# A change to a kernel

A Trainium2 kernel in raw Bass. Each change is traced through the code before it is run; then its result is given, and at the end why.

## The inputs

From the reference program:

~~~python
kernel_name = 'mk_gnn_ffn_d1_gnn_r8_b64d75'
~~~

The reference program's inputs, by name, type and shape:

~~~text
x: float32 [12500, 256]
src: int32 [200000]
dst: int32 [200000]
L0_gnn_W1: float32 [256, 256]
L0_gnn_b1: float32 [256]
L0_gnn_W2: float32 [256, 256]
L0_gnn_b2: float32 [256]
L0_gnn_eps: float32 []
L0_gnn_gamma: float32 [256]
L0_gnn_beta: float32 [256]
L0_ffn_gamma: float32 [256]
L0_ffn_beta: float32 [256]
L0_ffn_Wr: float32 [256, 8]
L0_ffn_br: float32 [8]
L0_ffn_W1: float32 [8, 256, 512]
L0_ffn_b1: float32 [8, 512]
L0_ffn_W2: float32 [8, 512, 256]
L0_ffn_b2: float32 [8, 256]
~~~

## The kernel

This version passes the check below. Parts that the changes do not touch are left out, as marked.

~~~python
from contextlib import ExitStack
import concourse.bass as bass
from concourse import mybir
F32, F16, I32, U32 = mybir.dt.float32, mybir.dt.float16, mybir.dt.int32, mybir.dt.uint32
ACT, ALU = mybir.ActivationFunctionType, mybir.AluOpType
AX_X = mybir.AxisListType.X
P = 128
D, KD = 256, 2
H, KH, E = 512, 4, 8
WPS = 4
STEPS = 25
WINDOWS = WPS * STEPS
ROWS = WINDOWS * P
EDGES = 200000
TILES = -(-EDGES // P)
TC = 13
TPAD = TC * P
NOWHERE = ROWS
U = 8
G = 4
TCOLS = TILES + U + 1
EPS = 1e-5
WSCALE = 64.0
CH = 10
CHUNKS = WINDOWS // CH
XB = 4
ZN = 8
RSQRT_SEED = float(0x5F3759DF)
def take(eng, sem, n=1):
    eng.wait_ge(sem, n)
    eng.sem_inc(sem, -n)
def done(eng, ins, sem):
    ins.then_inc(sem, 1)
    take(eng, sem)
# ... lines 35 to 40 left out
    for _ in range(3):
        done(dve, dve.tensor_tensor(a, y, y, ALU.mult), chain)
        done(dve, dve.tensor_tensor(a, a, hv, ALU.mult), chain)
        done(dve, dve.scalar_tensor_tensor(out=y, in0=a, scalar=1.5, in1=y, op0=ALU.add, op1=ALU.mult), chain)
def gnn_moe_kernel(nc, x, src_cols, dst_cols, dst_rows, gW1, gb1, gW2, gb2, geps, ggamma, gbeta,
                   fgamma, fbeta, fWr, fbr, fW1, fb1, fW2, fb2, out):
    table = nc.dram_tensor("normed_rows", (ROWS, 2 * D), F16, kind="Internal").ap()
    with ExitStack() as ctx:
        def sb(name, shape, dt=F32):
            return ctx.enter_context(nc.sbuf_tensor(name, shape, dt))
        def sem(name):
            return ctx.enter_context(nc.semaphore(name))
        psum = ctx.enter_context(nc.psum_tensor("psum", [P, 8, 512], F32))
# ... lines 54 to 58 left out
        nb_row = sb("nb_row", [1, 128], I32)
# ... lines 60 to 64 left out
        zeros16 = sb("zeros16", [P, 512], F16)
# ... lines 66 to 75 left out
        chain = sem("chain")
        const_in = sem("const_in")
        edges_in = sem("edges_in")
        with ExitStack() as first:
            def fsb(name, shape, dt=F32):
                return first.enter_context(nc.sbuf_tensor(name, shape, dt))
# ... lines 82 to 102 left out
            x_in = [first.enter_context(nc.semaphore(f"x_in{u}")) for u in range(XB)]
            pair_out = [first.enter_context(nc.semaphore(f"pair_out{s}")) for s in range(2)]
            x_free, stats_ready, high_ready, pair_ready = (
                first.enter_context(nc.semaphore(n)) for n in ("x_free", "stats_ready", "high_ready", "pair_ready"))
            h_free, pool_const, pool_chain = (
                first.enter_context(nc.semaphore(n)) for n in ("h_free", "pool_const", "pool_chain"))
            ends_ready, ends_turned, cols_ready, cols_turned = (
                first.enter_context(nc.semaphore(n)) for n in ("ends_ready", "ends_turned", "cols_ready", "cols_turned"))
            ident_ready = first.enter_context(nc.semaphore("ident_ready"))
            act_chain = first.enter_context(nc.semaphore("act_chain0"))
# ... lines 113 to 251 left out
            def _(pe):
                take(pe, ident_ready)
                take(pe, ends_ready)
                for n in range(2):
                    ins = pe.transpose(psum[0:WINDOWS, 0, n * P:(n + 1) * P], ends[:, n, :], ident[:])
                ins.then_inc(ends_turned, 1)
                take(pe, cols_ready)
                for n, col in enumerate((lo_k, nt_k)):
                    ins = pe.transpose(psum[0:1, 1, n * P:n * P + WINDOWS], col[0:WINDOWS, :],
                                       ident[0:WINDOWS, 0:WINDOWS])
                ins.then_inc(cols_turned, 1)
# ... lines 263 to 295 left out
        prime = sb("prime", [1, 2, 16])
        def agg(b):
            return psum[:, b, :]
        def f1(c):
            return psum[:, 2 + c % 2, :]
        def f2(tb):
            return psum[:, 4 + tb % 2, 0:D]
        mA, mB = psum[:, 6, :], psum[:, 7, :]
# ... lines 304 to 308 left out
        S = {n: sem(n) for n in names}
# ... lines 310 to 316 left out
        block = ctx.enter_context(nc.Block())
        def steps(eng, first_step, body, ffn_only):
            first_step()
            with eng.Fori(0, (STEPS - 3) // 2) as j:
                for u in range(2):
                    body(2 * j + 1 + u, u, False)
            body(STEPS - 2, 0, False)
            body(STEPS - 1, 1, True)
            ffn_only()
        @block.gpsimd
        def _(pool):
            pool.wait_ge(edges_in, 48)
            n_rounds = pool.value_load(rounds[0:1, 1:2], min_val=1, max_val=1 << 20)
# ... lines 330 to 334 left out
            with pool.Fori(0, n_rounds):
                for g in range(G):
# ... lines 337 to 346 left out
                    for j in range(U):
                        pool.indirect_dma_start(
                            ring[:, (g * U + j) * 2 * D:(g * U + j + 1) * 2 * D], None, table,
                            bass.IndirectOffsetOnAxis(ap=idx_now[:, g, j:j + 1], axis=0)).then_inc(landed[g], 16)
                    pool.reg_add(tile, tile, U)
                    pool.reg_add(left, left, -1)
        @block.sync
        def _(sp):
            n_rounds = sp.value_load(rounds[0:1, 1:2], min_val=1, max_val=1 << 20)
            with sp.Fori(0, n_rounds) as n:
                for g in range(G):
                    sp.wait_ge(landed[g], (n + 1) * (16 * U))
                    take(sp, S["onehot_ready"])
                    sp.sem_inc(S["batch_ready"], 1)
        @block.tensor
        def _(pe):
            place = pe.alloc_register("place")
            pe.reg_mov(place, 0)
            def sum_edges(k, bank):
                nb = pe.value_load(nb_row[0:1, bass.ds(k, 1)], min_val=1, max_val=1 << 20)
                pe.matmul(agg(bank), zeros16[:, 0:P], zeros16[:], start=True, stop=False)
                with pe.Fori(0, nb):
                    take(pe, S["batch_ready"])
                    at = pe.snap(place, min_val=0, max_val=(G - 1) * U * P)
                    row = pe.snap(at * (2 * D // P))
# ... lines 372 to 374 left out
                    ins.then_inc(S["batch_used"], 1)
                    pe.reg_add(place, place, U * P)
                    pe.reg_alu(place, place, G * U * P - 1, ALU.bitwise_and)
                pe.matmul(agg(bank)[:, 0:ZN], zeros16[:, 0:P], zeros16[:, 0:ZN], start=False, stop=True)\
                  .then_inc(S["agg_ready"], 1)
            def turn_z(p, bank, free):
                take(pe, S["z_ready"], 1 if p == 0 else 2)
                take(pe, free)
                for k in range(KD):
                    for i in range(2):
                        ins = pe.transpose(bank[:, k * D + i * P:k * D + (i + 1) * P],
                                           z[:, 2 * p + i, k * P:(k + 1) * P], ident[:])
                done(pe, ins, S["pe_chain"])
                pe.sem_inc(S["to_act"], 1)
                pe.sem_inc(S["z_free"], 1)
            def gnn1(p, bank, free):
                take(pe, S["zT_ready"])
                take(pe, free)
                for j in range(KD):
                    for k in range(KD):
                        ins = pe.matmul(bank[:, j * D:(j + 1) * D], gW1s[:, k, j * P:(j + 1) * P], zT[:, k, :],
                                        start=(k == 0), stop=(k == KD - 1))
                ins.then_inc(S["to_act"], 1)
            def gnn2(p, bank, free):
                take(pe, S["aT_ready"])
                take(pe, free)
                for i in range(2):
                    for k in range(KD):
                        ins = pe.matmul(bank[:, i * D:(i + 1) * D], aT[p][:, k, i * P:(i + 1) * P], gW2s[:, k, :],
                                        start=(k == 0), stop=(k == KD - 1))
                ins.then_inc(S["to_dve"], 1)
            def turn_x(p, bank, free):
                if p == 0:
                    take(pe, S["xn_ready"])
                take(pe, free)
                for k in range(KD):
                    for i in range(2):
                        ins = pe.transpose(bank[:, k * D + i * P:k * D + (i + 1) * P],
                                           r[:, 2 * p + i, k * P:(k + 1) * P], ident[:])
                ins.then_inc(S["to_act"], 1)
            def route(s):
                take(pe, S["xT_for_pe"], 2)
                take(pe, S["mA_free"])
                for i in range(WPS):
                    for k in range(KD):
                        ins = pe.matmul(mA[:, i * E:(i + 1) * E], xT32[:, k, i * P:(i + 1) * P], fWrs[:, k, :],
                                        start=(k == 0), stop=(k == KD - 1))
                ins.then_inc(S["to_dve"], 1)
            def turn_w(s):
                take(pe, S["wf_ready"])
                take(pe, S["mB_free"])
                for i in range(WPS):
                    ins = pe.transpose(mB[0:E, i * P:(i + 1) * P], wf[s][:, i, :], ident[:])
                ins.then_inc(S["to_dve"], 1)
            def out_bias(p, bank, free):
                if p == 0:
                    take(pe, S["wfT_ready"])
                take(pe, free)
                for i in range(2):
                    ins = pe.matmul(bank[:, i * D:(i + 1) * D], wfT[:, (2 * p + i) * P:(2 * p + i + 1) * P], b2s[:],
                                    start=True, stop=True)
                ins.then_inc(S["to_dve"], 1)
            def expert_in(e, c, s):
                if e == 0 and c == 0:
                    take(pe, S["xlo_ready"], 2)
                take(pe, S["f1_free"])
                n = 0
                for k in range(KD):
                    for w, v in ((w1hi, xThi), (w1lo, xThi), (w1hi, xTlo)):
                        ins = pe.matmul(f1(c), w[:, e, k, c * P:(c + 1) * P], v[s][:, k, :],
                                        start=(n == 0), stop=(n == 3 * KD - 1))
                        n += 1
                ins.then_inc(S["f1_ready"], 1)
            def expert_out(e, tb):
                if tb == 0:
                    take(pe, S["lo_ready"], KH)
                    pe.sem_inc(S["g_free"], KH)
                take(pe, S["f2_free"])
                cols = slice(tb * P, (tb + 1) * P)
                n = 0
# ... lines 455 to 460 left out
            def first_step():
                take(pe, S["opeps_ready"])
                pe.sem_inc(S["mA_free"], 1)
                pe.sem_inc(S["mB_free"], 1)
                sum_edges(0, 0)
                sum_edges(1, 1)
                take(pe, S["z_ready"])
                sum_edges(2, 0)
                turn_z(0, mA, S["mA_free"])
                gnn1(0, mA, S["mA_free"])
                gnn2(0, mA, S["mA_free"])
                sum_edges(3, 1)
# ... lines 473 to 476 left out
                sum_edges(5, 1)
                turn_x(0, mA, S["mA_free"])
                turn_x(1, mB, S["mB_free"])
            def body(b, s, last):
                for e in range(E + 1):
                    for c in range(KH):
                        if e < E:
                            expert_in(e, c, s)
                        if e > 0:
                            expert_out(e - 1, c)
                        if (e, c) == (0, 0):
                            route(s)
                        if (e, c) == (0, 1):
                            take(pe, S["z_ready"])
                            sum_edges(4 * b + 2, 0)
                        if (e, c) == (0, 2):
                            turn_w(s)
                        if (e, c) == (0, 3):
                            out_bias(0, mA, S["mA_free"])
                            out_bias(1, mB, S["mB_free"])
                        if (e, c) == (1, 0):
                            turn_z(0, mA, S["mA_free"])
                        if (e, c) == (1, 1):
                            gnn1(0, mA, S["mA_free"])
                        if (e, c) == (1, 2):
                            sum_edges(4 * b + 3, 1)
                        if (e, c) == (1, 3):
                            gnn2(0, mA, S["mA_free"])
                        if (e, c) == (2, 0):
                            turn_z(1, mB, S["mB_free"])
                        if (e, c) == (2, 1):
                            gnn1(1, mB, S["mB_free"])
                        if (e, c) == (2, 3):
                            gnn2(1, mB, S["mB_free"])
                        if (e, c) == (4, 0) and not last:
                            sum_edges(4 * b + 4, 0)
                        if (e, c) == (6, 0) and not last:
                            sum_edges(4 * b + 5, 1)
                        if (e, c) == (7, 0):
                            turn_x(0, mA, S["mA_free"])
                        if (e, c) == (7, 1):
                            turn_x(1, mB, S["mB_free"])
            def ffn_only():
                s = (STEPS - 1) % 2
                for e in range(E + 1):
                    for c in range(KH):
                        if e < E:
                            expert_in(e, c, s)
                        if e > 0:
                            expert_out(e - 1, c)
                        if (e, c) == (0, 0):
                            route(s)
                        if (e, c) == (0, 2):
                            turn_w(s)
                        if (e, c) == (0, 3):
                            out_bias(0, mA, S["mA_free"])
                            out_bias(1, mB, S["mB_free"])
            steps(pe, first_step, body, ffn_only)
        @block.scalar
        def _(act):
            w_pieces = [(fW1[e].rearrange("(k p) h -> p k h", p=P), KD) for e in range(E)] + \
                       [(fW2[e].rearrange("(k p) d -> p k d", p=P), KH) for e in range(E)]
            def load_x(b, s):
                act.dma_start(xw[s][:], x_step[STEPS - 1 - b]).then_inc(x_dma[s], 16)
            def norm_x(b, s, p):
                if p == 0:
                    take(act, x_dma[s], 16)
                take(act, S["hw_free"])
                for i in (2 * p, 2 * p + 1):
                    a = bass.ds(STEPS - 1 - b, 1)
                    ins = act.activation(hw[:, i, :], xw[s][:, i, :], ACT.Identity, bias=shift_step[:, i, a],
                                         scale=rstd_step[:, i, a])
                ins.then_inc(S["h_ready"], 1)
            def copy_zT(bank, free):
                take(act, S["to_act"])
                done(act, act.activation(zT[:].rearrange("p k n -> p (k n)"), bank, ACT.Identity), S["act_chain"])
                act.sem_inc(free, 1)
                act.sem_inc(S["zT_ready"], 1)
            def relu_a(p, bank, free):
                take(act, S["to_act"])
                for j in range(KD):
                    ins = act.activation(aT[p][:, j, :], bank[:, j * D:(j + 1) * D], ACT.Relu, bias=gb1s[:, j:j + 1])
                done(act, ins, S["act_chain"])
                act.sem_inc(free, 1)
                act.sem_inc(S["aT_ready"], 1)
            def copy_xT(p, s, bank, free):
                take(act, S["to_act"])
                cols = slice(2 * p * P, 2 * (p + 1) * P)
                for k in range(KD):
                    for dst in (xT32[:, k, cols], xThi[s][:, k, cols]):
                        ins = act.activation(dst, bank[:, k * D:(k + 1) * D], ACT.Identity, bias=fbs[:, k:k + 1],
                                             scale=fgs[:, k:k + 1])
                done(act, ins, S["act_chain"])
                act.sem_inc(free, 1)
                act.sem_inc(S["xT_for_dve"], 1)
                act.sem_inc(S["xT_for_pe"], 1)
            def apply(dst, v, ready):
                take(act, S["dev_ready"])
                for i in range(WPS):
                    ins = act.activation(dst[:, i, :], v[:, i, :], ACT.Identity, bias=small[:, 4, i:i + 1],
                                         scale=small[:, 3, i:i + 1])
                ins.then_inc(ready, 1)
            def gate_tanh():
                take(act, S["gap_ready"])
                act.activation(tanh[:], gap[:], ACT.Tanh, scale=0.5).then_inc(S["tanh_ready"], 1)
            def gelu(e, c):
                if c == 0:
                    take(act, S["hid_free"])
                take(act, S["f1_ready"])
                take(act, S["g_free"])
                for dst in (g32[:, c, :], hid_hi[e % 2][:, c, :]):
                    ins = act.activation(dst, f1(c), ACT.Gelu, bias=fb1s[:, e * KH + c:e * KH + c + 1],
                                         scale=1.0 / WSCALE)
                done(act, ins, S["act_chain"])
                act.sem_inc(S["f1_free"], 1)
                act.sem_inc(S["g_ready"], 1)
            def store_y(b, s):
                take(act, S["y_done"])
                act.dma_start(out_step[STEPS - 1 - b], y[s][:]).then_inc(out_dma[s], 16)
            def y_is_free(s):
                take(act, out_dma[s], 16)
                act.sem_inc(S["y_free"], 1)
# ... lines 599 to 616 left out
                act.sem_inc(S["g_free"], 4)
# ... lines 618 to 630 left out
                dst = (w1hi if n < E else w2hi)[:, n % E, :, :].rearrange("p k h -> p (k h)")
                take(act, w_dma[n % 2], 16)
                act.activation(dst, stage, ACT.Copy, scale=WSCALE).then_inc(S["w_hi"], 1)
            def body(b, s, last):
                for e in range(E + 1):
                    for c in range(KH):
                        if e < E:
                            gelu(e, c)
                        if (e, c) == (0, 0):
                            if not last:
                                take(act, S["x_free"])
                                load_x(b + 1, s)
                            norm_x(b, 1 - s, 1)
                        if (e, c) == (0, 1):
                            gate_tanh()
                        if (e, c) == (1, 0):
                            copy_zT(mA, S["mA_free"])
                        if (e, c) == (1, 1):
                            relu_a(0, mA, S["mA_free"])
                        if (e, c) == (2, 0):
                            copy_zT(mB, S["mB_free"])
                        if (e, c) == (2, 1):
                            relu_a(1, mB, S["mB_free"])
                        if (e, c) == (2, 3):
                            y_is_free(1 - s)
                        if (e, c) == (3, 1) and not last:
                            norm_x(b + 1, s, 0)
                        if (e, c) == (4, 0):
                            apply(t, r, S["applied"])
                        if (e, c) == (5, 3):
                            apply(t, y[1 - s], S["applied"])
                        if (e, c) == (6, 3):
                            apply(r, t, S["xn_ready"])
                        if (e, c) == (7, 1):
                            copy_xT(0, 1 - s, mA, S["mA_free"])
                        if (e, c) == (7, 2):
                            copy_xT(1, 1 - s, mB, S["mB_free"])
                store_y(b - 1, s)
            def ffn_only():
                s = (STEPS - 1) % 2
                for e in range(E):
                    for c in range(KH):
                        gelu(e, c)
                        if (e, c) == (0, 1):
                            gate_tanh()
                store_y(STEPS - 1, s)
                for s in range(2):
                    act.wait_ge(out_dma[s], 16)
            steps(act, first_step, body, ffn_only)
        @block.vector
        def _(dve):
            place, tile = dve.alloc_register("place"), dve.alloc_register("tile")
            dve.reg_mov(place, 0)
            def onehots(k, half):
                dve.reg_load(tile, lo_row[0:1, bass.ds(k, 1)])
                nb = dve.value_load(nb_row[0:1, bass.ds(k, 1)], min_val=1, max_val=1 << 20)
                done(dve, dve.tensor_scalar(iota_k[:, half, :], iota16[:], base[:, bass.ds(k, 1)], None, ALU.add), chain)
                with dve.Fori(0, nb):
                    take(dve, S["onehot_free"])
                    to = dve.snap(place, min_val=0, max_val=(G - 1) * U * P)
                    at = dve.snap(tile, min_val=0, max_val=TCOLS - U)
# ... lines 692 to 695 left out
                    dve.reg_add(place, place, U * P)
                    dve.reg_alu(place, place, G * U * P - 1, ALU.bitwise_and)
                    dve.reg_add(tile, tile, U)
            def add_z(i):
                if i % 2 == 0:
                    take(dve, S["h_ready"])
                    take(dve, S["z_free"])
                take(dve, S["agg_ready"])
                done(dve, dve.scalar_tensor_tensor(out=z[:, i, :], in0=hw[:, i, :], scalar=opeps[:, 0:1],
                                                   in1=agg(i % 2)[:, 0:D], op0=ALU.mult, op1=ALU.add), chain)
                dve.tensor_tensor(z[:, i, :], z[:, i, :], agg(i % 2)[:, D:2 * D], ALU.add).then_inc(S["z_ready"], 1)
            def residual(p, bank, free):
                two = slice(2 * p, 2 * p + 2)
                done(dve, dve.tensor_tensor(r[:, two, :], hw[:, two, :], gb2s[:].unsqueeze(1).broadcast_to([P, 2, D]),
                                            ALU.add), chain)
                dve.sem_inc(S["hw_free"], 1)
                take(dve, S["to_dve"])
                done(dve, dve.tensor_tensor(r[:, two, :], r[:, two, :], bank.rearrange("p (i d) -> p i d", i=2),
                                            ALU.add), chain)
                dve.sem_inc(free, 1)
            rstd, shift = small[:, 3, 0:WPS], small[:, 4, 0:WPS]
            def moments(v):
                for i in range(WPS):
                    ins = dve.bn_stats(bstats[:, i, :], v[:, i, :])
                done(dve, ins, chain)
                for i in range(WPS):
                    ins = dve.bn_aggr(bmv[:, i, :], bstats[:, i, :])
                done(dve, ins, chain)
            def deviations():
                rsqrt(dve, chain, rstd, bmv[:, :, 1], [small[:, n, 0:WPS] for n in range(3)])
                dve.scalar_tensor_tensor(out=shift, in0=bmv[:, :, 0], scalar=-1.0, in1=rstd,
                                         op0=ALU.mult, op1=ALU.mult).then_inc(S["dev_ready"], 1)
            def over_i(a):
                return a.unsqueeze(1).broadcast_to([P, WPS, D])
            def ln_gamma():
                take(dve, S["applied"])
                done(dve, dve.tensor_tensor(t[:], t[:], over_i(ggs[:]), ALU.mult), chain)
            def ln_beta():
                done(dve, dve.tensor_tensor(t[:], t[:], over_i(gbs[:]), ALU.add), chain)
            def add_x(s):
                take(dve, S["y_free"])
                done(dve, dve.scalar_tensor_tensor(out=y[s][:], in0=t[:], scalar=0.0, in1=xw[s][:], op0=ALU.max,
                                                   op1=ALU.add), chain)
                dve.sem_inc(S["x_free"], 1)
            def second_moments():
                take(dve, S["applied"])
                moments(t)
            def split_xT(p, s):
                take(dve, S["xT_for_dve"])
                cols = slice(2 * p * P, 2 * (p + 1) * P)
                dve.tensor_tensor(xTlo[s][:, :, cols], xT32[:, :, cols], xThi[s][:, :, cols], ALU.subtract)\
                   .then_inc(S["xlo_ready"], 1)
            def top_two():
# ... lines 749 to 751 left out
                dve.sem_inc(S["mA_free"], 1)
                for i in range(WPS):
                    ins = dve.max(top[:, i, :], logit[:, i, :])
                done(dve, ins, chain)
                dve.tensor_tensor(gap[:], top[:, :, 0], top[:, :, 1], ALU.subtract).then_inc(S["gap_ready"], 1)
                for i in range(WPS):
                    ins = dve.max_index(top_i[:, i, :], top[:, i, :], logit[:, i, :])
                done(dve, ins, chain)
                done(dve, dve.tensor_copy(top_f[:], top_i[:]), chain)
            def gates(s):
                take(dve, S["tanh_ready"])
                half = 0.5 / WSCALE
# ... lines 764 to 771 left out
                dve.sem_inc(S["wf_ready"], 1)
            def copy_wfT():
                take(dve, S["to_dve"])
                done(dve, dve.tensor_copy(wfT, mB[0:E, :]), chain)
                dve.sem_inc(S["mB_free"], 1)
                dve.sem_inc(S["wfT_ready"], 1)
            def start_y(p, s, bank, free):
                take(dve, S["to_dve"])
                two = slice(2 * p, 2 * p + 2)
                done(dve, dve.tensor_tensor(y[s][:, two, :], y[s][:, two, :], bank.rearrange("p (i d) -> p i d", i=2),
                                            ALU.add), chain)
                dve.sem_inc(free, 1)
            def rest_of_gelu(e, c):
                take(dve, S["g_ready"])
                dve.tensor_tensor(hid_lo[e % 2][:, c, :], g32[:, c, :], hid_hi[e % 2][:, c, :],
                                  ALU.subtract).then_inc(S["lo_ready"], 1)
            def add_y(e, tb, s):
                take(dve, S["f2_ready"])
                if tb == WPS - 1:
                    dve.sem_inc(S["hid_free"], 1)
                ins = dve.scalar_tensor_tensor(out=y[s][:, tb, :], in0=f2(tb), scalar=wf[s][:, tb, e:e + 1],
                                               in1=y[s][:, tb, :], op0=ALU.mult, op1=ALU.add)
                if (e, tb) == (E - 1, WPS - 1):
                    done(dve, ins, chain)
                    dve.sem_inc(S["f2_free"], 1)
                    dve.sem_inc(S["y_done"], 1)
                else:
                    ins.then_inc(S["f2_free"], 1)
            def first_step():
                dve.sem_inc(S["z_free"], 2)
                dve.sem_inc(S["f2_free"], 2)
# ... lines 803 to 809 left out
                for n in range(2 * E):
# ... lines 811 to 813 left out
                    dve.scalar_tensor_tensor(out=lo[:, n % E].rearrange("p k h -> p (k h)"), in0=stage, scalar=WSCALE,
                                             in1=hi[:, n % E].rearrange("p k h -> p (k h)"), op0=ALU.mult,
                                             op1=ALU.subtract).then_inc(S["stage_free"], 1)
                onehots(2, 0)
                add_z(1)
# ... lines 819 to 835 left out
                add_z(1)
                split_xT(0, 0)
                split_xT(1, 0)
            def body(b, s, last):
                for e in range(E + 1):
                    for c in range(KH):
                        if (e, c) == (0, 0):
                            onehots(4 * b + 2, 0)
                        if e < E:
                            rest_of_gelu(e, c)
                        if e > 0:
                            add_y(e - 1, c, s)
                        if (e, c) == (0, 0):
                            top_two()
                        if (e, c) == (0, 1):
                            gates(s)
                        if (e, c) == (0, 2):
                            copy_wfT()
                        if (e, c) == (0, 3):
                            start_y(0, s, mA, S["mA_free"])
                            start_y(1, s, mB, S["mB_free"])
                        if (e, c) == (1, 0):
                            add_z(2)
                        if (e, c) == (1, 1):
                            onehots(4 * b + 3, 1)
                        if (e, c) == (1, 3):
                            add_z(3)
                        if (e, c) == (2, 0):
                            residual(0, mA, S["mA_free"])
                        if (e, c) == (3, 0):
                            residual(1, mB, S["mB_free"])
                        if (e, c) == (3, 1):
                            moments(r)
                        if (e, c) == (3, 2):
                            deviations()
                        if (e, c) == (3, 3) and not last:
                            onehots(4 * b + 4, 0)
                        if (e, c) == (4, 1):
                            ln_gamma()
                        if (e, c) == (4, 2):
                            ln_beta()
                        if (e, c) == (4, 3):
                            add_x(1 - s)
                        if (e, c) == (5, 0):
                            moments(y[1 - s])
                        if (e, c) == (5, 1):
                            deviations()
                        if (e, c) == (5, 2) and not last:
                            add_z(0)
                        if (e, c) == (5, 3) and not last:
                            onehots(4 * b + 5, 1)
                        if (e, c) == (6, 0):
                            second_moments()
                        if (e, c) == (6, 1):
                            deviations()
                        if (e, c) == (7, 0) and not last:
                            add_z(1)
                        if (e, c) == (7, 2):
                            split_xT(0, 1 - s)
                        if (e, c) == (7, 3):
                            split_xT(1, 1 - s)
            def ffn_only():
                dve.sem_inc(S["onehot_ready"], G)
                s = (STEPS - 1) % 2
                for e in range(E + 1):
                    for c in range(KH):
                        if e < E:
                            rest_of_gelu(e, c)
                        if e > 0:
                            add_y(e - 1, c, s)
                        if (e, c) == (0, 0):
                            top_two()
                        if (e, c) == (0, 1):
                            gates(s)
                        if (e, c) == (0, 2):
                            copy_wfT()
                        if (e, c) == (0, 3):
                            start_y(0, s, mA, S["mA_free"])
                            start_y(1, s, mB, S["mB_free"])
            steps(dve, first_step, body, ffn_only)
def kernel(**inputs):
    import numpy as np
# ... lines 918 to 937 left out
    args = [nc.dram_tensor("in_" + n, a.shape, mybir.dt.from_np(a.dtype), kind="ExternalInput").ap()
            for n, a in arrays.items()]
    out = nc.dram_tensor("out", (ROWS, D), F32, kind="ExternalOutput").ap()
# ... lines 941 to 944 left out
~~~

## The check

Each version is built for the chip and then run in the instruction-level simulator with its race detector on. The run must end, and the outputs must be finite and agree with the reference within bounds. A version can fail by a data race, a semaphore race, a deadlock, NaN or inf, wrong values, a read of memory that it has not written, or a refusal by the build. The simulator fills memory that was never written with NaN and refuses most reads of bytes that still belong to an earlier tile. The race detector takes semaphore waits and drains, with what follows from them, as order. Queue order serves between TensorE's matmuls and transposes, except in the row-tile case below; on another engine it does not order a compute instruction's write after an earlier compute instruction's read, whatever the distance. It also counts as data races, when nothing orders them, two engines on one PSUM bank and 32-partition quadrant, reads included; two matmuls from different row tiles of one tiling mode into one bank and quadrant; and two Pool instructions in which different Q7 cores both read or both write the same 16 partitions, the cores being counted from each operand's start partition. A wait on an engine's compute instruction covers its earlier compute instructions. Most reads of SBUF or PSUM bytes last written under another tensor's name are refused, padding included.

## Change 1, to the kernel above

~~~diff
--- before.py
+++ after.py
@@ -25,6 +25,9 @@
 CHUNKS = WINDOWS // CH
 XB = 4
 ZN = 8
+LAG = 5
+NE = E * KH
+PARTS = ((12, 2), (14, 1), (16, 1), (19, 1), (22, None))
 RSQRT_SEED = float(0x5F3759DF)
 def take(eng, sem, n=1):
     eng.wait_ge(sem, n)
@@ -317,12 +320,15 @@
         block = ctx.enter_context(nc.Block())
         def steps(eng, first_step, body, ffn_only):
             first_step()
+            body(1, 0, True, False)
             with eng.Fori(0, (STEPS - 3) // 2) as j:
                 for u in range(2):
-                    body(2 * j + 1 + u, u, False)
-            body(STEPS - 2, 0, False)
-            body(STEPS - 1, 1, True)
+                    body(2 * j + 2 + u, 1 - u, False, False)
+            body(STEPS - 1, 1, False, True)
             ffn_only()
+        def second_product(n):
+            m = (n - LAG) % NE
+            return m // KH, m % KH, n < LAG
         @block.gpsimd
         def _(pool):
             pool.wait_ge(edges_in, 48)
@@ -362,10 +368,9 @@
         def _(pe):
             place = pe.alloc_register("place")
             pe.reg_mov(place, 0)
-            def sum_edges(k, bank):
-                nb = pe.value_load(nb_row[0:1, bass.ds(k, 1)], min_val=1, max_val=1 << 20)
-                pe.matmul(agg(bank), zeros16[:, 0:P], zeros16[:], start=True, stop=False)
-                with pe.Fori(0, nb):
+            left, now = pe.alloc_register("left"), pe.alloc_register("now")
+            def sum_batches(bank, n):
+                with pe.Fori(0, n):
                     take(pe, S["batch_ready"])
                     at = pe.snap(place, min_val=0, max_val=(G - 1) * U * P)
                     row = pe.snap(at * (2 * D // P))
@@ -375,10 +380,26 @@
                     ins.then_inc(S["batch_used"], 1)
                     pe.reg_add(place, place, U * P)
                     pe.reg_alu(place, place, G * U * P - 1, ALU.bitwise_and)
-                pe.matmul(agg(bank)[:, 0:ZN], zeros16[:, 0:P], zeros16[:, 0:ZN], start=False, stop=True)\
-                  .then_inc(S["agg_ready"], 1)
+            def sum_part(bank, most, first, last):
+                if first:
+                    pe.matmul(agg(bank), zeros16[:, 0:P], zeros16[:], start=True, stop=False)
+                pe.reg_alu(now, left, 1 << 20 if most is None else most, ALU.min)
+                pe.reg_alu(left, left, now, ALU.subtract)
+                n = pe.snap(now, min_val=0, max_val=1 << 20)
+                if first:
+                    sum_batches(bank, n)
+                else:
+                    with pe.If(n > 0):
+                        sum_batches(bank, n)
+                if last:
+                    pe.matmul(agg(bank)[:, 0:ZN], zeros16[:, 0:P], zeros16[:, 0:ZN], start=False, stop=True)\
+                      .then_inc(S["agg_ready"], 1)
+            def sum_edges(k, bank):
+                pe.reg_load(left, nb_row[0:1, bass.ds(k, 1)])
+                sum_part(bank, None, True, True)
             def turn_z(p, bank, free):
-                take(pe, S["z_ready"], 1 if p == 0 else 2)
+                if p == 1:
+                    take(pe, S["z_ready"], 2)
                 take(pe, free)
                 for k in range(KD):
                     for i in range(2):
@@ -446,9 +467,6 @@
                         n += 1
                 ins.then_inc(S["f1_ready"], 1)
             def expert_out(e, tb):
-                if tb == 0:
-                    take(pe, S["lo_ready"], KH)
-                    pe.sem_inc(S["g_free"], KH)
                 take(pe, S["f2_free"])
                 cols = slice(tb * P, (tb + 1) * P)
                 n = 0
@@ -466,6 +484,7 @@
                 sum_edges(1, 1)
                 take(pe, S["z_ready"])
                 sum_edges(2, 0)
+                take(pe, S["z_ready"])
                 turn_z(0, mA, S["mA_free"])
                 gnn1(0, mA, S["mA_free"])
                 gnn2(0, mA, S["mA_free"])
@@ -477,60 +496,66 @@
                 sum_edges(5, 1)
                 turn_x(0, mA, S["mA_free"])
                 turn_x(1, mB, S["mB_free"])
-            def body(b, s, last):
-                for e in range(E + 1):
-                    for c in range(KH):
-                        if e < E:
-                            expert_in(e, c, s)
-                        if e > 0:
-                            expert_out(e - 1, c)
-                        if (e, c) == (0, 0):
-                            route(s)
-                        if (e, c) == (0, 1):
-                            take(pe, S["z_ready"])
-                            sum_edges(4 * b + 2, 0)
-                        if (e, c) == (0, 2):
-                            turn_w(s)
-                        if (e, c) == (0, 3):
-                            out_bias(0, mA, S["mA_free"])
-                            out_bias(1, mB, S["mB_free"])
-                        if (e, c) == (1, 0):
-                            turn_z(0, mA, S["mA_free"])
-                        if (e, c) == (1, 1):
-                            gnn1(0, mA, S["mA_free"])
-                        if (e, c) == (1, 2):
-                            sum_edges(4 * b + 3, 1)
-                        if (e, c) == (1, 3):
-                            gnn2(0, mA, S["mA_free"])
-                        if (e, c) == (2, 0):
-                            turn_z(1, mB, S["mB_free"])
-                        if (e, c) == (2, 1):
-                            gnn1(1, mB, S["mB_free"])
-                        if (e, c) == (2, 3):
-                            gnn2(1, mB, S["mB_free"])
-                        if (e, c) == (4, 0) and not last:
-                            sum_edges(4 * b + 4, 0)
-                        if (e, c) == (6, 0) and not last:
-                            sum_edges(4 * b + 5, 1)
-                        if (e, c) == (7, 0):
-                            turn_x(0, mA, S["mA_free"])
-                        if (e, c) == (7, 1):
-                            turn_x(1, mB, S["mB_free"])
+            def experts(n, s, first):
+                if n < NE:
+                    expert_in(n // KH, n % KH, s)
+                if n % KH < 2 and not (first and n < KH):
+                    count = (1, KH - 1)[n % KH]
+                    take(pe, S["lo_ready"], count)
+                    pe.sem_inc(S["g_free"], count)
+                if not (first and n < LAG):
+                    e, tb, _ = second_product(n)
+                    expert_out(e, tb)
+            def body(b, s, first, last):
+                for n in range(NE):
+                    experts(n, s, first)
+                    if n == 0:
+                        route(s)
+                    if n == 1:
+                        take(pe, S["z_ready"])
+                        sum_edges(4 * b + 2, 0)
+                    if n == 4:
+                        turn_w(s)
+                    if n == 6:
+                        out_bias(0, mA, S["mA_free"])
+                        out_bias(1, mB, S["mB_free"])
+                    if n == 7:
+                        take(pe, S["z_ready"])
+                        sum_edges(4 * b + 3, 1)
+                    if n == 8:
+                        turn_z(0, mA, S["mA_free"])
+                    if n == 10:
+                        gnn1(0, mA, S["mA_free"])
+                    if n == 11:
+                        turn_z(1, mB, S["mB_free"])
+                    if n == 12:
+                        gnn2(0, mA, S["mA_free"])
+                    if n == 13:
+                        gnn1(1, mB, S["mB_free"])
+                    if n == 15:
+                        gnn2(1, mB, S["mB_free"])
+                    for i, (at, most) in enumerate(PARTS):
+                        if n == at and not last:
+                            if i == 0:
+                                pe.reg_load(left, nb_row[0:1, bass.ds(4 * b + 4, 1)])
+                            sum_part(0, most, i == 0, most is None)
+                    if n == 26 and not last:
+                        sum_edges(4 * b + 5, 1)
+                    if n == 28:
+                        turn_x(0, mA, S["mA_free"])
+                    if n == 29:
+                        turn_x(1, mB, S["mB_free"])
             def ffn_only():
                 s = (STEPS - 1) % 2
-                for e in range(E + 1):
-                    for c in range(KH):
-                        if e < E:
-                            expert_in(e, c, s)
-                        if e > 0:
-                            expert_out(e - 1, c)
-                        if (e, c) == (0, 0):
-                            route(s)
-                        if (e, c) == (0, 2):
-                            turn_w(s)
-                        if (e, c) == (0, 3):
-                            out_bias(0, mA, S["mA_free"])
-                            out_bias(1, mB, S["mB_free"])
+                for n in range(NE + LAG):
+                    experts(n, s, False)
+                    if n == 0:
+                        route(s)
+                    if n == 4:
+                        turn_w(s)
+                    if n == 6:
+                        out_bias(0, mA, S["mA_free"])
+                        out_bias(1, mB, S["mB_free"])
             steps(pe, first_step, body, ffn_only)
         @block.scalar
         def _(act):
@@ -631,48 +656,48 @@
                 dst = (w1hi if n < E else w2hi)[:, n % E, :, :].rearrange("p k h -> p (k h)")
                 take(act, w_dma[n % 2], 16)
                 act.activation(dst, stage, ACT.Copy, scale=WSCALE).then_inc(S["w_hi"], 1)
-            def body(b, s, last):
-                for e in range(E + 1):
-                    for c in range(KH):
-                        if e < E:
-                            gelu(e, c)
-                        if (e, c) == (0, 0):
-                            if not last:
-                                take(act, S["x_free"])
-                                load_x(b + 1, s)
-                            norm_x(b, 1 - s, 1)
-                        if (e, c) == (0, 1):
-                            gate_tanh()
-                        if (e, c) == (1, 0):
-                            copy_zT(mA, S["mA_free"])
-                        if (e, c) == (1, 1):
-                            relu_a(0, mA, S["mA_free"])
-                        if (e, c) == (2, 0):
-                            copy_zT(mB, S["mB_free"])
-                        if (e, c) == (2, 1):
-                            relu_a(1, mB, S["mB_free"])
-                        if (e, c) == (2, 3):
-                            y_is_free(1 - s)
-                        if (e, c) == (3, 1) and not last:
-                            norm_x(b + 1, s, 0)
-                        if (e, c) == (4, 0):
-                            apply(t, r, S["applied"])
-                        if (e, c) == (5, 3):
-                            apply(t, y[1 - s], S["applied"])
-                        if (e, c) == (6, 3):
-                            apply(r, t, S["xn_ready"])
-                        if (e, c) == (7, 1):
-                            copy_xT(0, 1 - s, mA, S["mA_free"])
-                        if (e, c) == (7, 2):
-                            copy_xT(1, 1 - s, mB, S["mB_free"])
-                store_y(b - 1, s)
+            def body(b, s, first, last):
+                for n in range(NE):
+                    gelu(n // KH, n % KH)
+                    if n == 0:
+                        if not last:
+                            take(act, S["x_free"])
+                            load_x(b + 1, s)
+                        norm_x(b, 1 - s, 1)
+                    if n == 2:
+                        gate_tanh()
+                    if n == 6 and not first:
+                        store_y(b - 2, 1 - s)
+                    if n == 8:
+                        copy_zT(mA, S["mA_free"])
+                    if n == 10:
+                        relu_a(0, mA, S["mA_free"])
+                    if n == 11:
+                        copy_zT(mB, S["mB_free"])
+                    if n == 13:
+                        relu_a(1, mB, S["mB_free"])
+                    if n == 14 and not last:
+                        norm_x(b + 1, s, 0)
+                    if n == 15:
+                        y_is_free(1 - s)
+                    if n == 17:
+                        apply(t, r, S["applied"])
+                    if n == 22:
+                        apply(t, y[1 - s], S["applied"])
+                    if n == 26:
+                        apply(r, t, S["xn_ready"])
+                    if n == 28:
+                        copy_xT(0, 1 - s, mA, S["mA_free"])
+                    if n == 29:
+                        copy_xT(1, 1 - s, mB, S["mB_free"])
             def ffn_only():
                 s = (STEPS - 1) % 2
-                for e in range(E):
-                    for c in range(KH):
-                        gelu(e, c)
-                        if (e, c) == (0, 1):
-                            gate_tanh()
+                for n in range(NE):
+                    gelu(n // KH, n % KH)
+                    if n == 2:
+                        gate_tanh()
+                    if n == 6:
+                        store_y(STEPS - 2, 1 - s)
                 store_y(STEPS - 1, s)
                 for s in range(2):
                     act.wait_ge(out_dma[s], 16)
@@ -681,11 +706,13 @@
         def _(dve):
             place, tile = dve.alloc_register("place"), dve.alloc_register("tile")
             dve.reg_mov(place, 0)
-            def onehots(k, half):
+            left, now = dve.alloc_register("left"), dve.alloc_register("now")
+            def open_window(k, half):
                 dve.reg_load(tile, lo_row[0:1, bass.ds(k, 1)])
-                nb = dve.value_load(nb_row[0:1, bass.ds(k, 1)], min_val=1, max_val=1 << 20)
+                dve.reg_load(left, nb_row[0:1, bass.ds(k, 1)])
                 done(dve, dve.tensor_scalar(iota_k[:, half, :], iota16[:], base[:, bass.ds(k, 1)], None, ALU.add), chain)
-                with dve.Fori(0, nb):
+            def onehot_batches(half, n):
+                with dve.Fori(0, n):
                     take(dve, S["onehot_free"])
                     to = dve.snap(place, min_val=0, max_val=(G - 1) * U * P)
                     at = dve.snap(tile, min_val=0, max_val=TCOLS - U)
@@ -696,6 +723,18 @@
                     dve.reg_add(place, place, U * P)
                     dve.reg_alu(place, place, G * U * P - 1, ALU.bitwise_and)
                     dve.reg_add(tile, tile, U)
+            def onehots_part(half, most, first):
+                dve.reg_alu(now, left, 1 << 20 if most is None else most, ALU.min)
+                dve.reg_alu(left, left, now, ALU.subtract)
+                n = dve.snap(now, min_val=0, max_val=1 << 20)
+                if first:
+                    onehot_batches(half, n)
+                else:
+                    with dve.If(n > 0):
+                        onehot_batches(half, n)
+            def onehots(k, half):
+                open_window(k, half)
+                onehots_part(half, None, True)
             def add_z(i):
                 if i % 2 == 0:
                     take(dve, S["h_ready"])
@@ -795,6 +834,9 @@
                     done(dve, ins, chain)
                     dve.sem_inc(S["f2_free"], 1)
                     dve.sem_inc(S["y_done"], 1)
+                elif e == 0 and tb < 2:
+                    done(dve, ins, chain)
+                    dve.sem_inc(S["f2_free"], 1)
                 else:
                     ins.then_inc(S["f2_free"], 1)
             def first_step():
@@ -836,82 +878,80 @@
                 add_z(1)
                 split_xT(0, 0)
                 split_xT(1, 0)
-            def body(b, s, last):
-                for e in range(E + 1):
-                    for c in range(KH):
-                        if (e, c) == (0, 0):
-                            onehots(4 * b + 2, 0)
-                        if e < E:
-                            rest_of_gelu(e, c)
-                        if e > 0:
-                            add_y(e - 1, c, s)
-                        if (e, c) == (0, 0):
-                            top_two()
-                        if (e, c) == (0, 1):
-                            gates(s)
-                        if (e, c) == (0, 2):
-                            copy_wfT()
-                        if (e, c) == (0, 3):
-                            start_y(0, s, mA, S["mA_free"])
-                            start_y(1, s, mB, S["mB_free"])
-                        if (e, c) == (1, 0):
-                            add_z(2)
-                        if (e, c) == (1, 1):
-                            onehots(4 * b + 3, 1)
-                        if (e, c) == (1, 3):
-                            add_z(3)
-                        if (e, c) == (2, 0):
-                            residual(0, mA, S["mA_free"])
-                        if (e, c) == (3, 0):
-                            residual(1, mB, S["mB_free"])
-                        if (e, c) == (3, 1):
-                            moments(r)
-                        if (e, c) == (3, 2):
-                            deviations()
-                        if (e, c) == (3, 3) and not last:
-                            onehots(4 * b + 4, 0)
-                        if (e, c) == (4, 1):
-                            ln_gamma()
-                        if (e, c) == (4, 2):
-                            ln_beta()
-                        if (e, c) == (4, 3):
-                            add_x(1 - s)
-                        if (e, c) == (5, 0):
-                            moments(y[1 - s])
-                        if (e, c) == (5, 1):
-                            deviations()
-                        if (e, c) == (5, 2) and not last:
+                onehots(6, 0)
+            def experts(n, s, first):
+                if not (first and n < LAG):
+                    e, tb, before = second_product(n)
+                    add_y(e, tb, 1 - s if before else s)
+                if n < NE:
+                    rest_of_gelu(n // KH, n % KH)
+            def body(b, s, first, last):
+                for n in range(NE):
+                    experts(n, s, first)
+                    if n == 0:
+                        top_two()
+                    if n == 2:
+                        gates(s)
+                    if n == 3:
+                        add_z(2)
+                    if n == 4:
+                        copy_wfT()
+                        onehots(4 * b + 3, 1)
+                    if n == 6:
+                        start_y(0, s, mA, S["mA_free"])
+                        start_y(1, s, mB, S["mB_free"])
+                    if n == 9:
+                        add_z(3)
+                    if n == 12:
+                        residual(0, mA, S["mA_free"])
+                    if n == 15:
+                        residual(1, mB, S["mB_free"])
+                        moments(r)
+                    if n == 16:
+                        deviations()
+                    if n == 18:
+                        ln_gamma()
+                        ln_beta()
+                    if n == 19:
+                        add_x(1 - s)
+                    if n == 20:
+                        moments(y[1 - s])
+                    if n == 21:
+                        deviations()
+                    if n == 24:
+                        second_moments()
+                    if n == 25:
+                        deviations()
+                    if n == 30:
+                        split_xT(0, 1 - s)
+                        split_xT(1, 1 - s)
+                    if not last:
+                        for i, (at, most) in enumerate(PARTS):
+                            if n == at - 2:
+                                if i == 0:
+                                    open_window(4 * b + 4, 0)
+                                onehots_part(0, most, i == 0)
+                        if n == 23:
                             add_z(0)
-                        if (e, c) == (5, 3) and not last:
                             onehots(4 * b + 5, 1)
-                        if (e, c) == (6, 0):
-                            second_moments()
-                        if (e, c) == (6, 1):
-                            deviations()
-                        if (e, c) == (7, 0) and not last:
+                        if n == 27:
                             add_z(1)
-                        if (e, c) == (7, 2):
-                            split_xT(0, 1 - s)
-                        if (e, c) == (7, 3):
-                            split_xT(1, 1 - s)
+                        if n == 29:
+                            onehots(4 * b + 6, 0)
             def ffn_only():
                 dve.sem_inc(S["onehot_ready"], G)
                 s = (STEPS - 1) % 2
-                for e in range(E + 1):
-                    for c in range(KH):
-                        if e < E:
-                            rest_of_gelu(e, c)
-                        if e > 0:
-                            add_y(e - 1, c, s)
-                        if (e, c) == (0, 0):
-                            top_two()
-                        if (e, c) == (0, 1):
-                            gates(s)
-                        if (e, c) == (0, 2):
-                            copy_wfT()
-                        if (e, c) == (0, 3):
-                            start_y(0, s, mA, S["mA_free"])
-                            start_y(1, s, mB, S["mB_free"])
+                for n in range(NE + LAG):
+                    experts(n, s, False)
+                    if n == 0:
+                        top_two()
+                    if n == 2:
+                        gates(s)
+                    if n == 4:
+                        copy_wfT()
+                    if n == 6:
+                        start_y(0, s, mA, S["mA_free"])
+                        start_y(1, s, mB, S["mB_free"])
             steps(dve, first_step, body, ffn_only)
 def kernel(**inputs):
     import numpy as np
~~~

### Trace

1. The diff, in order.
   - Constants: `LAG = 5`, `NE = 32`, `PARTS`.
   - `steps`: `body(1, 0, True, False)` is peeled, the loop runs b = 2..23, then body(24, 1), then `ffn_only`. `second_product` is new.
   - PE: `sum_edges` is split into parts with registers `left` and `now`. `turn_z(0)` loses its take of `z_ready`. The `lo_ready`/`g_free` lines move from `expert_out` to `experts`. The body and `ffn_only` schedules use n.
   - ScalarE: the body uses n, and `store_y` is delayed to n = 6 of the next body.
   - VectorE: `onehots` is split, `add_y` gains `done` for e = 0, tb < 2, and the window for 4b+6 is built at n = 29. The schedule uses n.

2. Loop and parity. j = 0 gives b = 2, s = 1 and b = 3, s = 0. j = 10 gives b = 22, s = 1 and b = 23, s = 0. Body(24, 1) follows, and `ffn_only` uses s = 0. Body b runs the experts of step b-1 in `y[s]`, with s = (b-1) % 2. For n < 5 the lagged product belongs to step b-2 and uses `1 - s`. Parities hold.

3. Stores. The product m = 31 falls at n = 4 of the next body, where `add_y` gives `y_done`. `store_y(b - 2, 1 - s)` at n = 6 takes it, and `y_is_free(1 - s)` at n = 15 waits for its DMA before `add_x(1 - s)` at n = 19. Body 24 stores step 22, and `ffn_only` stores 23 from `y[1]` and 24 from `y[0]`. Body 1 needs `out_dma[1]` primed, as before; those lines are left out. The order closes.

4. Can `start_y` at n = 6 collide with `add_y(0, 0)` at n = 5 and `add_y(0, 1)` at n = 6, all in `y[s]`? The new branch `elif e == 0 and tb < 2: done(dve, ins, chain)` waits for each before the next instruction. Addition commutes, so the value is also right. `gates(s)` at n = 2 precedes these uses of `wf[s]`.

5. `z_ready` on PE. Body b starts with the increments of `add_z(0)` and `add_z(1)` made in the previous body. n = 1 takes one before bank 0 is reused, and n = 7 takes one before bank 1 is reused. `turn_z(0)` at n = 8 is covered by both. `turn_z(1)` at n = 11 takes two, from `add_z(2)` and `add_z(3)`, before bank 0 opens again at n = 12. In `first_step` the added take before `turn_z(0)` supplies the second. Some `first_step` lines are left out.

6. mA/mB and their messages. `to_act` order on PE is turn_z 8, gnn1 10, turn_z 11, gnn1 13, turn_x 28 and 29. ScalarE takes them at 8, 10, 11, 13, 28, 29. `to_dve` is route 0, turn_w 4, out_bias 6 and 6, gnn2 12 and 15. VectorE takes them at 0, 4, 6, 6, 12, 15. `zT` is overwritten at ScalarE n = 11 only after `relu_a(0)` took the message of gnn1(0), which had read it. These agree.

7. Edge windows. `open_window(4b+4)` at VectorE n = 10 and parts at 10, 12, 14, 17, 20 match PE parts at 12, 14, 16, 19, 22 in number and size. Both split with the same `min`. Window 4b+6 at n = 29 is summed at n = 1 of the next body; b = 23 gives 98 = 4·24+2. VectorE at n = 29 must finish before `split_xT` at n = 30, while PE needs `xlo_ready` at its next n = 0. So that window must fit in the G = 4 ring slots. The mean is 1563/100, about 16 tiles, or 2 to 3 batches of 8. Whether any window exceeds 4 depends on inputs whose distribution is not printed. This stays a possible hang only.

8. `iota_k` halves. Half 0 is rewritten at n = 10 and n = 29, and half 1 at n = 4 and n = 23. Between the last read and each rewrite stand several `done` calls, for instance those of `moments` and `deviations`, whose waits cover earlier VectorE instructions. No race here.

9. Hidden-buffer reuse. `gelu(e, 0)` at n = 4e takes `hid_free`, given by `add_y(e-2, 3)` at VectorE n = 4(e-2)+3+5 = 4e, ahead of `rest_of_gelu(e, 0)`. PE at n = 4e issues `expert_in`, then the product of (e-2, 3), which needs nothing from `gelu(e, 0)`. No cycle there.

10. `lo_ready` in the steady state. PE executes `if n % KH < 2 and not (first and n < KH)`, with `count = (1, KH - 1)[n % KH]`. In body 1: n = 4 takes 1, n = 5 takes 3, total 4, just before `expert_out(0, 0)`. At n = 8 the total is 5, and at n = 9 it is 8. `g_free` starts at 4 and is returned in the same counts, so `g32[:, 0]` is reused after `rest_of_gelu(e-1, 0)`. The middle is sound.

11. `lo_ready` at the end. `ffn_only` runs `for n in range(NE + LAG)`, so n = 0..36.
    - n = 32: 32 % 4 = 0, takes 1.
    - n = 33: 33 % 4 = 1, takes 3.
    - n = 34, 35: none.
    - n = 36: 36 % 4 = 0, takes 1 again.

    Is there an increment for that last take? Increments come only from `rest_of_gelu`, which is guarded by `if n < NE`: 32 for each of 24 bodies and `ffn_only`, so 25·32 = 800. Takes: body 1 has 7·4 = 28, bodies 2..24 have 23·32 = 736, and `ffn_only` has 32 + 1 + 3 + 1 = 37. The sum is 801.

12. Could a hidden priming supply the extra one? The old `expert_out` took KH at each tb = 0: 8·4·25 = 800 against 800 increments. Nothing needed a prime, and a spare count would have let PE read `hid_lo` before its last column was ready. With the printed increments the semaphore is 0 after n = 33 of `ffn_only`, so `take(pe, S["lo_ready"], 1)` at n = 36 waits for ever.

13. Consequence. `expert_out(7, 3)` follows that take, so its `f2_ready` never comes. VectorE stops in `add_y(7, 3)` at n = 36, `y_done` is never given, and ScalarE stops in `store_y(STEPS - 1, s)`. No engine left can raise `lo_ready`.

14. Builder matters. The new register operations, `If` and `Fori` with a register bound resemble forms already in the kernel or are ordinary control flow. The new `done` and moved instructions use the same operands and engines as before. Nothing printed shows a refusal, and no new tensor is introduced.

15. Weighing. The possible hang of step 7 depends on the edge distribution. The missing increment of steps 11 to 13 is met on every schedule, at the very end of the run. No data race was found that would come before it. The forecast is a deadlock, with PE waiting on `lo_ready` at n = 36 of `ffn_only`.

Verdict before the run: it deadlocks (chance of passing: 3 in 100).

### Result

The version deadlocked.

~~~text
DeadlockException: Deadlock detected!
simulate(): machine quiescent with 5 timeline(s) still parked — deadlock:
  The program has branches, so an instruction said to be still to come may never run.
  Core 0: PE is stuck at I-9601 (EventSemaphore, just before kernel.py:475): lo_ready (Sem156) is 0 and must be >= 1. Everything found on this core that adds to it has run; DVE I-15655 (TensorTensor, kernel.py:825) is the last in program order.
  Core 0: SP is stuck at I-15689 (EventSemaphore): barrier_Pool_Activation_PE_DVE_SP_release (Sem97) is 0 and must be >= 1. PL I-15692 (EventSemaphore) would add 4, but comes 1 instruction after I-15691, where PL is stuck.
  Core 0: PL is stuck at I-15691 (EventSemaphore): barrier_Pool_Activation_PE_DVE_SP_gather (Sem96) is 1 and must be >= 4. ACT I-15682 (Drain, just after kernel.py:620) would add 1, but comes 4 instructions after I-11965, where ACT is stuck; 2 more instructions would add to it.
  Core 0: ACT is stuck at I-11965 (EventSemaphore, just before kernel.py:620): y_done (Sem160) is 0 and must be >= 1. DVE I-15676 (EventSemaphore, just after kernel.py:831) would add 1, but comes 5 instructions after I-15670, where DVE is stuck.
  Core 0: DVE is stuck at I-15670 (EventSemaphore, just before kernel.py:831): f2_ready (Sem157) is 0 and must be >= 1. PE I-9616 (Matmult, kernel.py:475) would add 1, but comes 14 instructions after I-9601, where PE is stuck.
~~~

## Trying a fix

Steps 11 to 13 found it: the take at n = 36 of `ffn_only` is the 801st against 800 increments. It is PE's I-9601 with `lo_ready` at 0; DVE (`f2_ready`, I-15670) and ACT (`y_done`, I-11965) wait behind it. The takes must end at n = 33.

~~~diff
--- before.py
+++ after.py
@@ -500,5 +500,5 @@
                 if n < NE:
                     expert_in(n // KH, n % KH, s)
-                if n % KH < 2 and not (first and n < KH):
+                if n % KH < 2 and n < NE + KH and not (first and n < KH):
                     count = (1, KH - 1)[n % KH]
                     take(pe, S["lo_ready"], count)
~~~

The bound leaves the takes at n = 32 and n = 33 and drops only the one at n = 36, so takes are 28 + 736 + 36 = 800. `hid_lo` is complete after n = 33. One unclaimed `g_free` return goes too, which no later `gelu` needs. The stuck point lies near the end, so no window hung the ring. A race behind the stuck point, or a wrong value seen only after completion, is the remaining risk. Chance of passing: 90 in 100.

The patched version passed the check.

The pass confirms the 800 takes and that no second fault hid behind the stop for these inputs; the patched version was not run on a chip. The bound `n < NE + KH` cures the fault. It drops one take and one `g_free` return after the last `gelu`, adds no order, and keeps the skewed schedule, the split windows and their overlap. The VectorE `experts` already guards `rest_of_gelu` with `n < NE`, so no other printed place needs mending.

## Why change 1 failed

The rule comes from the code: `take` waits for a count and subtracts it, so the takes of a semaphore may not exceed its increments. Before the change the take stood in `expert_out` under `if tb == 0`, so it ran once for each expert and could not outrun the columns.

A chip would hang too: the count is short whatever the timing, and the Trainium skill's page on debugging hangs lists unsatisfiable semaphore waits among the usual causes.

The trace in hindsight. The forecast was right. Step 11 decided it, by counting `ffn_only` past n = 33; step 12 weighed a hidden prime against the old counts, and step 13 gave the chain that the message shows. These steps hold.

Step 7 left open whether a window needs more than 4 batches. The run reached n = 36 of `ffn_only`, past every edge window, and the patched version keeps that schedule and ends, so the possible hang of step 7 is settled for the check's inputs only. Step 14's builder doubt is settled too, since the program was built and simulated. Steps 3 and 5 rested partly on left-out lines of `first_step` and the priming; the passing run bears them out.

To carry over. When a skewed loop runs past its producer's range to drain a lag, evaluate every semaphore take on the extra trips, under whatever guard it stands, and check that the total count taken does not exceed the total increments.
